# A change to a kernel

A Trainium2 kernel in raw Bass. Each change is traced through the code before it is run; then its result is given, and at the end why.

## The inputs

The reference program's inputs, by name, type and shape:

~~~text
x: float32 [4, 256, 256]
ctx_2048: float32 [4, 256, 256]
L0_ffn_gate_w: float32 [64, 256]
L0_ffn_e_bias: float32 [64]
L0_ffn_gate_proj: float32 [64, 176, 256]
L0_ffn_up_proj: float32 [64, 176, 256]
L0_ffn_down_proj: float32 [64, 256, 176]
L0_ffn_shared_gate_w: float32 [352, 256]
L0_ffn_shared_up_w: float32 [352, 256]
L0_ffn_shared_down_w: float32 [256, 352]
~~~

## The kernel

This version passes the check below. Parts that the changes do not touch are left out, as marked.

~~~python
import concourse.bass as bass
from concourse import mybir
from contextlib import ExitStack
def xattn_moe_kernel(
    nc: bass.Bass,
    x: bass.AP,
    ctx_kn: bass.AP,
    gate_kn: bass.AP,
    e_bias: bass.AP,
    w_gu: bass.AP,
    w_down: bass.AP,
    ws_gu: bass.AP,
    ws_down: bass.AP,
    xs: bass.AP,
# ... lines 15 to 21 stand in the diff
    P = 128
    H = x.shape[2]
    T = P * x.shape[1]
    E = gate_kn.shape[2]
    I = w_down.shape[1]
    GU = 2 * I
    C = T // P
    KB = H // P
    BATCH = ctx_kn.shape[1] // KB
    CPB = C // BATCH
# ... lines 32 to 38 stand in the diff
    SW = [min(P, IS - a) for a in range(0, IS, P)]
    NS = len(SW)
    TH = T // 2
    assert E & (E - 1) == 0
    assert I0 <= P and I % 2 == 0
    MAX_SLOTS = (T * TOPK + E * (P - 1)) // P
    R = 4
    LAST = 4
    CL = C // LAST
    BLOCK = 8
    QUADS = -(-MAX_SLOTS // R)
# ... lines 50 to 58 stand in the diff
    with ctx:
        def sb(name, shape, dt=fp32):
            return ctx.enter_context(nc.sbuf_tensor(name, shape, dt))
        def sem(name):
            return ctx.enter_context(nc.semaphore(name))
        ident = sb("ident", [P, P])
        ident_bf = sb("ident_bf", [P, P], bf16)
# ... lines 66 to 68 left out
        before_f = sb("before_f", [E, E])
# ... lines 70 to 75 left out
        ones_f = sb("ones_f", [P, P])
# ... lines 77 to 83 stand in the diff
        top_col = sb("top_col", [TOPK, 1])
        rank_quads = sb("rank_quads", [1, TOPK])
        rank_tab = sb("rank_tab", [1, TOPK], i32)
        xc = sb("xc", [P, C * H + BATCH * KB * H])
        x_sb = xc[:, 0:C * H].rearrange("p (c h) -> p c h", c=C)
# ... lines 89 to 99 left out
        early = sb("early", [P, 3 * C * H])
# ... lines 101 to 121 left out
        HALF_C = BATCH * KB * H // 2
        early_t = sb("early_t", [P, 4 * H])
# ... lines 124 to 130 stand in the diff
        gtop = sb("gtop", [P, C * NGROUP, 8])
# ... lines 132 to 139 left out
        mask_bf = sb("mask_bf", [P, C, E], bf16)
        wsum = sb("wsum", [P, C])
# ... lines 142 to 148 stand in the diff
        cum_col = sb("cum_col", [E, 2])
        begin_col = sb("begin_col", [E, 2])
# ... lines 151 to 168 stand in the diff
        quads_f = sb("quads_f", [1, 2])
        last_used = sb("last_used", [1, 1])
        s_silu = early[:, 3 * C * H - 2 * TH:3 * C * H].rearrange("p (b t) -> p b t", b=2)
# ... lines 172 to 174 left out
        fin = x1
# ... lines 176 to 181 stand in the diff
        gu_lo = sb("gu_lo", [P, 2, KB * GU], fp32r)
# ... lines 183 to 194 stand in the diff
        ld_c, ld_gate, ld_bias, ld_sh = (sem(n) for n in ("ld_c", "ld_gate", "ld_bias", "ld_sh"))
        cqs_ok, dqq_ok, qs_ok, qv_ok = (sem(n) for n in ("cqs_ok", "dqq_ok", "qs_ok", "qv_ok"))
        made = sem("made")
        dve = sem("dve")
        ln_var, ln_std = sem("ln_var"), sem("ln_std")
        camax_ok, camaxT_ok, cmx_v, cmx_ok, cbc_ok = (sem(n) for n in ("camax_ok", "camaxT_ok", "cmx_v", "cmx_ok", "cbc_ok"))
        cv_ok, cq_ok, t_ok, tx_ok = (sem(n) for n in ("cv_ok", "cq_ok", "t_ok", "tx_ok"))
        shift_ok, ln_ok = sem("shift_ok"), sem("ln_ok")
        xq_ok, xqT_ps, xqT_ok, att_ps, att_used = (sem(n) for n in ("xq_ok", "xqT_ps", "xqT_ok", "att_ps", "att_used"))
        xf_ok, xfT_ps, xfT_ok, logit_ps, score_ok = (sem(n) for n in ("xf_ok", "xfT_ps", "xfT_ok", "logit_ps", "score_ok"))
        mask_ok, cnt_ps, cnt_ok, pre_ps, off_ps, ntl_ok, cum_ps, before_ok = (
# ... lines 206 to 211 stand in the diff
            sem(n) for n in ("sh_gu", "sh_act", "sh_up", "sh_int", "sh_int_v", "sh_out", "sh_fin"))
# ... lines 213 to 223 stand in the diff
            sem(n) for n in ("rT_ps", "rT_ok", "gu_ps", "silu_ok", "inter_ok", "iT_ps", "iT_ok", "out_ps", "y_ok"))
# ... lines 225 to 236 stand in the diff
                    with eng.Fori(first, first + BLOCK, 2) as pair:
                        for n in range(2):
# ... lines 239 to 244 stand in the diff
            eng.dma_start(d_ring[:, r, :, :], w_down[bass.ds(e, 1), :, :].rearrange("a (s p) h -> p (a s) h", p=I0)).then_inc(d_in[r], 16)
        def quads_of(eng):
# ... lines 247 to 256 stand in the diff
            v.wait_ge(sh_out, c + 1)
            v.tensor_tensor(fin[:, c, :], OB[c % 2][:, 0:H], x1[:, c, :], ALU.add).then_inc(sh_fin, 1)
        def rows_high(act, b):
            act.activation(r_hi[:, b, :, :], XT[b][:, 0:H].rearrange("p (k t) -> p k t", k=KB), ACT.Copy).then_inc(rhi_ok, 1)
        def number(eng, register):
# ... lines 262 to 268 stand in the diff
        def weights_high(act, nth, b):
            act.activation(gu_hi[:, b:b + 1, :], gu_ring[:, bass.ds(nth % R, 1), :], ACT.Copy).then_inc(ghi_ok, 1)
        def weights_low(v, nth, b, count):
            v.wait_ge(ghi_ok, count)
            v.tensor_tensor(gu_lo[:, b:b + 1, :], gu_ring[:, bass.ds(nth % R, 1), :], gu_hi[:, b:b + 1, :].bitcast(fp32),
                            ALU.subtract).then_inc(glo_ok, 1)
# ... lines 275 to 295 left out
        def _(sp):
            for h in range(2):
                sp.dma_start(x_sb[:, h * HC:(h + 1) * HC, :], x[:, h * HC:(h + 1) * HC, :]).then_inc(ld_x[h], 16)
            sp.dma_start(c_sb[:, :, :], ctx_kn).then_inc(ld_c, 16)
            sp.dma_start(gate_sb[:, :, :], gate_kn).then_inc(ld_gate, 16)
            sp.dma_start(bias_sb[:, :], e_bias.partition_broadcast(P)).then_inc(ld_bias, 16)
            sp.dma_start(sgu_sb[:, :, :], ws_gu).then_inc(ld_sh, 16)
            full = IS // P * P
# ... lines 304 to 314 stand in the diff
            def first_slot(n):
                return sp.value_load(first_tab[0:1, bass.ds(n, 1)], min_val=1, max_val=MAX_SLOTS)
            def announce(loaded, place, loads, there):
                sp.wait_ge(loaded[place], loads * 16)
                sp.sem_inc(there, 1)
# ... lines 320 to 337 left out
            quads = quads_of(sp)
            sp.wait_ge(glo_ok, first)
            load_gu(sp, e, 0)
            with sp.Fori(0, E // R - 1) as i:
                with sp.If(i < rings):
                    e, first = used_expert(i * R + R), first_slot(i * R + 1)
                    for r in range(R):
# ... lines 345 to 348 left out
                        sp.wait_ge(out_ps, first)
                        load_down(sp, e, r)
                        announce(d_in, (r - 1) % R, i + (1 if r == 0 else 2), down_there)
# ... lines 352 to 357 stand in the diff
            sp.wait_ge(done, 16 * LAST)
        @block.gpsimd
        def _(pool):
            steps = [0]
            def step(ins):
                steps[0] += 1
                ins.then_inc(made, 1)
            def cut(t, pattern, mult, op, fill):
                pool.affine_select(out=t, in_=t, compare_op=op, fill=fill, base=0, pattern=pattern,
                                   channel_multiplier=mult).then_inc(made, 1)
                steps[0] += 1
            step(pool.memset(ident[:, :], 0.0))
            step(pool.memset(ident_bf[:, :], 0.0))
            step(pool.memset(tri_bf[:, :], 1.0))
# ... lines 372 to 381 stand in the diff
            step(pool.iota(iota_row[:, :], pattern=[[1, COLS]], base=0, channel_multiplier=0,
                           allow_small_or_imprecise_dtypes=True))
            step(pool.iota(window_end[:, :], pattern=[[P, COLS]], base=P, channel_multiplier=0,
                           allow_small_or_imprecise_dtypes=True))
# ... lines 386 to 395 left out
            for u in range(POOL_UNITS):
# ... lines 397 to 399 left out
                pool.tensor_tensor(s_int[0:w, u, :], s_silu[0:w, u % 2, :], s_up[0:w, u % 2, :], ALU.mult).then_inc(sh_int, 1)
# ... lines 401 to 431 stand in the diff
            act.activation(std[:, :], var_e[:, :], ACT.Sqrt).then_inc(ln_std, 1)
# ... lines 433 to 467 left out
            for h in range(2):
                for b in range(h * HC // 2, (h + 1) * HC // 2):
                    act.wait_ge(xfT_ps, b + 1)
                    act.activation(xfT[:, :, 2 * b * P:(2 * b + 2) * P].rearrange("p k (c t) -> p c k t", t=P),
                                   bank[XF_BANK[b]][:, :].rearrange("p (c k t) -> p c k t", c=2, k=KB), ACT.Copy).then_inc(xfT_ok, 1)
# ... lines 473 to 475 left out
                act.activation(scores[:, h * HC:(h + 1) * HC, :], bank[LOGIT_BANK[h]][:, 0:HC * E].rearrange(
# ... lines 477 to 504 stand in the diff
            act.wait_ge(gu_ps, 1)
            act.activation(silu[:, 0, :], GB[0][:, 0:I], ACT.Silu).then_inc(silu_ok, 1)
            nth = number(act, first_nths[2])
# ... lines 508 to 517 stand in the diff
                    act.activation(iT[:, r % 2, :, :], IT[r % 2][0:I0, 0:2 * P].rearrange("p (s t) -> p s t", s=2),
# ... lines 519 to 541 stand in the diff
        @block.vector
        def _(v):
            made_by = [0]
            def step(ins):
                made_by[0] += 1
                ins.then_inc(dve, 1)
            def settle():
                v.wait_ge(dve, made_by[0])
# ... lines 550 to 577 left out
            def scales(src, floor, mul, div, to):
                step(v.tensor_scalar(div[:, :], src, floor, None, ALU.max))
                settle()
                step(v.reciprocal(mul[:, :], div[:, :]))
# ... lines 582 to 588 stand in the diff
                    step(v.bn_stats(stats[:, c, :], x_sb[:, c, :]))
# ... lines 590 to 714 left out
            step(v.scalar_tensor_tensor(early_key[:, :], each, most[:, FIRST_OF_MOST:FIRST_OF_MOST + 1], early_key[:, :], ALU.is_ge, ALU.subtract))
            v.wait_ge(cnt_ok, 1)
            step(v.tensor_scalar(ntl[:, :], cnt[:, :], 1.0 / P, (P - 1.0) / P - HALF, ALU.mult, ALU.add))
            settle()
# ... lines 719 to 734 stand in the diff
            settle()
            step(v.scalar_tensor_tensor(key[:, :, :], pos[:, :, :], 1.0, mask_bf[:, :, :], ALU.add, ALU.mult))
            settle()
            for c in range(C):
                step(v.max(pos8[:, c, :], key[:, c, :]))
            settle()
            v.tensor_scalar(sidx[:, :, :], pos8[:, :, :], -1.0, None, ALU.add).then_inc(place_ok, 1)
# ... lines 742 to 748 stand in the diff
            step(v.tensor_tensor(begin_col[:, :], bank[1][0:E, CUM:CUM + 2], nh_bf[:, :], ALU.subtract))
            step(v.tensor_scalar(quads_f[:, 0:1], bank[1][0:1, TOTAL:TOTAL + 1], 1.0 / R, (R - 1.0) / R - 0.375, ALU.mult, ALU.add))
            settle()
            v.tensor_scalar(slot_ge[:, :], iota_row[0:E, :], cum_col[:, 0:1], None, ALU.is_ge).then_inc(ge_ok, 1)
# ... lines 753 to 766 stand in the diff
            step(v.tensor_scalar(quads_f[:, 1:2], nth_ps[:, COLS - 1:COLS], 1.0 / R, (R - 1.0) / R - 0.375 - 1.0, ALU.mult, ALU.add))
# ... lines 768 to 793 stand in the diff
            v.wait_ge(top_ps, 1)
            v.tensor_reduce(top_col[:, :], bank[0][0:TOPK, TURN:TURN + P], X, ALU.max).then_inc(max_ok, 1)
            vector_out(v, 2)
            v.wait_ge(max_ps, 1)
            step(v.tensor_scalar(rank_quads[:, :], bank[0][0:1, TOP_ROW:TOP_ROW + TOPK], 1.0 / QROWS, -(QROWS + 1) / (2.0 * QROWS), ALU.mult, ALU.add))
            vector_out(v, 3)
# ... lines 800 to 806 stand in the diff
                vector_out(v, c)
# ... lines 808 to 810 left out
            quads = quads_of(v)
            experts, nths = four_registers(v, "v_expert"), four_registers(v, "v_nth")
            load_quad(v, experts + nths, 0, EXPERT, NTH)
            for f in range(2):
                v.wait_ge(rT_ps, f + 1)
# ... lines 816 to 824 stand in the diff
                    expert = number(v, experts[r])
# ... lines 826 to 847 stand in the diff
            pe.wait_ge(camax_ok, 1)
            pe.transpose(bank[0][0:16, 0:P], camax[:, :], ident[:, :]).then_inc(camaxT_ok, 1)
            pe.wait_ge(cmx_ok, 1)
            pe.matmul(bank[1][:, 0:16], ones_f[0:16, :], cdiag[:, :], start=True, stop=True).then_inc(cbc_ok, 1)
            for h in range(2):
                pe.wait_ge(xq_ok, h + 1)
                to = bank[2 + h][:, :].bitcast(bf16).rearrange("p (c k t) -> p c k t", c=HC, k=KB)
                for c in range(HC):
                    for k in range(KB):
                        ins = pe.transpose(to[:, c, k, :], xq[:, h * HC + c, k * P:(k + 1) * P], ident_bf[:, :])
# ... lines 858 to 881 left out
            def shared_gate_up(u):
# ... lines 883 to 888 left out
                for which in range(2):
                    for k in range(KB):
                        at = which * IS + s * P
                        ins = pe.matmul(bank[4 + which - 2 * (u % 2)][0:SW[s], :], sgu_sb[:, k, at:at + SW[s]],
                                        xfT[:, k, h * TH:(h + 1) * TH], start=(k == 0), stop=(k == KB - 1))
                ins.then_inc(sh_gu, 1)
            def shared_down(c):
                h, at = c // HC, (c % HC) * P
# ... lines 897 to 901 left out
                for s in range(NS):
                    ins = pe.matmul(OB[c % 2][:, 0:H], s_int[0:SW[s], h * NS + s, at:at + P], sd_sb[0:SW[s], s, :],
                                    start=(s == 0), stop=(s == NS - 1))
                ins.then_inc(sh_out, 1)
# ... lines 906 to 911 stand in the diff
                ins.then_inc(cnt_ps, 1)
                for c in range(C):
                    for d in range(c + 1):
                        ins = pe.matmul(bank[0][:, c * E:(c + 1) * E], (tri_bf if d == c else ones_bf)[:, :], mask_bf[:, d, :],
                                        start=(d == 0), stop=(d == c))
# ... lines 917 to 933 stand in the diff
                    for t, (weight, beyond) in enumerate(terms):
                        ins = pe.matmul(bank[1][0:1, a:a + n], weight, beyond[:, :], start=(t == 0), stop=(t == len(terms) - 1))
                ins.then_inc(slot_ps, 1)
            def needs():
                pe.wait_ge(need_ok, 1)
                pe.matmul(bank[0][0:1, NEED:NEED + COLS], ones_f[0:TOPK, 0:1], window_ge[:, :], start=True, stop=True).then_inc(need_ps, 1)
            def tops():
                pe.wait_ge(top_ok, 1)
                pe.transpose(bank[0][0:TOPK, TURN:TURN + P], rank_top[:, :], ident[:, :]).then_inc(top_ps, 1)
            def top_row():
                pe.wait_ge(max_ok, 1)
                pe.matmul(bank[0][0:1, TOP_ROW:TOP_ROW + TOPK], top_col[:, :], ident[0:TOPK, 0:TOPK], start=True, stop=True).then_inc(max_ps, 1)
# ... lines 946 to 954 left out
            shared_gate_up(UNITS - 2)
            cumulate()
# ... lines 957 to 962 stand in the diff
            for c in range(2, C):
# ... lines 964 to 966 left out
            def turn_rows(r, b):
                for k in range(KB):
                    ins = pe.transpose(XT[b][:, k * P:(k + 1) * P], rows[:, r, k * P:(k + 1) * P], ident[:, :])
                ins.then_inc(rT_ps, 1)
            def gate_up(b):
                parts = [(gu, r, k) for k in range(KB) for gu, r in ((gu_hi, r_hi), (gu_lo, r_hi), (gu_hi, r_lo))]
                for s, (gu, r, k) in enumerate(parts):
                    ins = pe.matmul(GB[b][:, 0:GU], r[:, b, k, :], gu[:, b, k * GU:(k + 1) * GU],
# ... lines 975 to 987 left out
            def quad(i, odd, pair):
                for r in range(R):
                    b = r % 2
                    place = odd * R + r + 2
                    pe.wait_ge(row_in[place % RING], pair * 8 + (16 if place < RING else 32))
                    turn_rows(place % RING, b)
                    pe.wait_ge(inter_ok, i * R + (r + 1))
                    for s in range(2):
                        ins = pe.transpose(IT[b][0:I0, s * P:(s + 1) * P], inter[:, b, s * I0:(s + 1) * I0], ident[:, :])
                    ins.then_inc(iT_ps, 1)
                    pe.wait_ge(glo_ok, i * R + (r + 2))
                    pe.wait_ge(rT_ok, i * R + (r + 2))
                    gate_up((r + 1) % 2)
                    nth = number(pe, nths[r])
                    place = bass.ds(nth % R, 1)
                    pe.wait_ge(down_there, (nth & (E - 1)) + 1)
                    if r == R - 1:
                        pe.load(nths, nth_tab[0:1, bass.ds(i * R + R, R)])
                    pe.wait_ge(iT_ok, i * R + (r + 1))
                    for s in range(2):
# ... lines 1008 to 1013 stand in the diff
    import concourse.bacc as bacc
# ... lines 1015 to 1023 left out
    xs = arr(x)
# ... lines 1025 to 1030 left out
    host = {
# ... lines 1032 to 1038 left out
        "ws_down": arr(L0_ffn_shared_down_w).T,
    }
    host = {k: np.ascontiguousarray(v) for k, v in host.items()}
# ... lines 1042 to 1049 stand in the diff
    return r.results[0]["out"].transpose(1, 0, 2).reshape(b, s, h)
~~~

## The check

Each version is built for the chip and then run in the instruction-level simulator with its race detector on. The run must end, and the outputs must be finite and agree with the reference within bounds. A version can fail by a data race, a semaphore race, a deadlock, NaN or inf, wrong values, a read of memory that it has not written, or a refusal by the build. The simulator fills memory that was never written with NaN and refuses most reads of bytes that still belong to an earlier tile.

## Change 1, to the kernel above

~~~diff
--- before.py
+++ after.py
@@ -15,7 +15,7 @@
     ys: bass.AP,
     out: bass.AP,
 ):
-    fp32, fp32r, bf16, fp16, i32 = mybir.dt.float32, mybir.dt.float32r, mybir.dt.bfloat16, mybir.dt.float16, mybir.dt.int32
+    fp32, fp32r, bf16, i32, u8 = mybir.dt.float32, mybir.dt.float32r, mybir.dt.bfloat16, mybir.dt.int32, mybir.dt.uint8
     ALU = mybir.AluOpType
     ACT = mybir.ActivationFunctionType
     X = mybir.AxisListType.X
@@ -32,7 +32,9 @@
     HC = C // 2
     TOPK, NGROUP, TOPG = 8, 8, 4
     GSZ = E // NGROUP
-    ROW = H + E
+    TAIL = E // 4 + 1
+    ROW = H + E + TAIL
+    RANKS, BASE = 4 * (H + E), ROW - 1
     LN_EPS, FP8_MAX, ACT_EPS, W_EPS, SCALE = 1e-5, 448.0, 1e-4, 1e-6, 2.5
     I0 = I // 2
     IS = ws_down.shape[0]
@@ -50,9 +52,14 @@
     RING = 2 * R
     AHEAD = 5
     COLS = R * (QUADS + 1) + AHEAD
-    ROWS = T * TOPK
+    Y_QUADS = 6
+    YRING = Y_QUADS * R
+    CREDIT = 16 * Y_QUADS
     QROWS = R * P
-    FILLS = QUADS * R // C
+    FILLS = QUADS * R // RING + 1
+    PLANES_ON_PE = 3
+    UNCHOSEN = 1.0 * TOPK
+    PAD_TAIL = 3.0 + 64.25 * 2.0 ** -14
     HALF = 127.0 / 256.0
     ROUND = 1.5 * 2.0 ** 23
     ctx = ExitStack()
@@ -77,7 +84,9 @@
         tie = sb("tie", [P, NGROUP, NGROUP])
         iota_row = sb("iota_row", [P, COLS])
         window_end = sb("window_end", [TOPK, COLS])
-        no_row = sb("no_row", [P, ROW])
+        own_apart = sb("own_apart", [E, E])
+        rank_by = sb("rank_by", [E, E], bf16)
+        maskT = sb("maskT", [E, T], bf16)
         rank_low = sb("rank_low", [P, TOPK])
         low_col = sb("low_col", [TOPK, 1])
         rank_top = sb("rank_top", [P, TOPK])
@@ -124,7 +133,8 @@
         xqT = early_t[:, :].bitcast(bf16).rearrange("p (c k t) -> p c k t", c=C, k=KB)
         x1 = sb("x1", [P, C, H])
         xw = sb("xw", [P, C, ROW])
-        xf, cw = xw[:, :, 0:H], xw[:, :, H:ROW]
+        xf, cw = xw[:, :, 0:H], xw[:, :, H:H + E]
+        xw_ranks = xw[:, :, :].bitcast(u8)[:, :, RANKS:RANKS + E]
         xfT = sb("xfT", [P, KB, T])
         scores = sb("scores", [P, C, E])
         choice = sb("choice", [P, C, E])
@@ -142,7 +152,6 @@
         winv = sb("winv", [P, C])
         cnt = sb("cnt", [E, P])
         ntl = sb("ntl", [E, P])
-        excess = sb("excess", [E, P])
         nh_bf = sb("nh_bf", [E, 2], bf16)
         has = sb("has", [E, 1])
         offset = sb("offset", [P, E])
@@ -151,18 +160,16 @@
         pos = sb("pos", [P, C, E])
         key = sb("key", [P, C, E])
         pos8 = sb("pos8", [P, C, 8])
-        yos8 = sb("yos8", [P, C, 8])
         sidx = sb("sidx", [P, C, 8], i32)
-        yidx = sb("yidx", [P, C, 8], i32)
+        home = sb("home", [P, YRING], i32)
         slot_ge = sb("slot_ge", [E, COLS])
         used_ge = sb("used_ge", [E, E + 1])
         slot_from = sb("slot_from", [E, COLS])
         used_from = sb("used_from", [E, E + 1])
-        window = sb("window", [TOPK, COLS])
         window_ge = sb("window_ge", [TOPK, COLS])
         nth_tab = sb("nth_tab", [1, COLS], i32)
-        start_tab = sb("start_tab", [1, 2, AHEAD], i32)
-        quad_tab = sb("quad_tab", [1, QUADS + 1, 4, R], i32)
+        start_tab = sb("start_tab", [1, AHEAD], i32)
+        quad_tab = sb("quad_tab", [1, QUADS + 1, 3, R], i32)
         used_tab = sb("used_tab", [1, E + 1], i32)
         first_tab = sb("first_tab", [1, E + 1], i32)
         sizes = sb("sizes", [1, 2], i32)
@@ -176,6 +183,7 @@
         gu_ring = early_c[:, 0:R * KB * GU].rearrange("p (r n) -> p r n", r=R)
         d_ring = sb("d_ring", [I0, R, 2, H])
         rows = sb("rows", [P, RING, ROW])
+        rows_u8 = rows[:, :, :].bitcast(u8)
         r_hi = sb("r_hi", [P, 2, KB, P], fp32r)
         r_lo = sb("r_lo", [P, 2, KB, P], fp32r)
         gu_hi = sb("gu_hi", [P, 2, KB * GU], fp32r)
@@ -183,12 +191,13 @@
         silu = early_t[:, 0:2 * I].rearrange("p (b i) -> p b i", b=2)
         inter = early_t[:, 2 * I:4 * I].rearrange("p (b i) -> p b i", b=2)
         iT = early_c[0:I0, R * KB * GU:R * KB * GU + 4 * P].rearrange("p (b s t) -> p b s t", b=2, s=2)
-        y = sb("y", [P, 2, R, H])
         PLANE = C * H
+        y = early[:, 0:YRING * H].rearrange("p (r h) -> p r h", r=YRING)
         s_int_f = s_int[:, :, :].rearrange("p u t -> p (u t)")
-        late = sb("late", [P, PLANE])
-        homes = [(early, 3), (xc, 2), (late, 1), (s_int_f, 1)]
-        back = [home[:, n * PLANE:(n + 1) * PLANE].rearrange("p (c h) -> p c h", c=C) for home, count in homes for n in range(count)] + [xf]
+        late = sb("late", [P, 2 * PLANE])
+        homes = [(late, 2), (xc, 2), (s_int_f, 1)]
+        back = [place[:, n * PLANE:(n + 1) * PLANE].rearrange("p (c h) -> p c h", c=C) for place, count in homes for n in range(count)]
+        back += [xfT[:, :, :].rearrange("p k t -> p (k t)").rearrange("p (c h) -> p c h", c=C), xf, back[0]]
         bank = [ctx.enter_context(nc.psum_tensor(f"bank{b}", [P, 512], fp32)) for b in range(8)]
         XT, GB, IT, OB = bank[0:2], bank[2:4], bank[4:6], bank[6:8]
         ld_x = [sem(f"ld_x{h}") for h in range(2)]
@@ -206,6 +215,8 @@
             sem(n) for n in ("mask_ok", "cnt_ps", "cnt_ok", "pre_ps", "off_ps", "ntl_ok", "cum_ps", "before_ok"))
         pos_ok, place_ok, home_ok, low_ok, need_ok, need_ps = (
             sem(n) for n in ("pos_ok", "place_ok", "home_ok", "low_ok", "need_ok", "need_ps"))
+        turned_ps, turned_ok, rank_by_ok, rank_ps, rank_ok = (
+            sem(n) for n in ("turned_ps", "turned_ok", "rank_by_ok", "rank_ps", "rank_ok"))
         ge_ok, slot_ps, regs_ok = (sem(n) for n in ("ge_ok", "slot_ps", "regs_ok"))
         cw_ok = sem("cw_ok")
         sh_gu, sh_act, sh_up, sh_int, sh_int_v, sh_out, sh_fin = (
@@ -213,11 +224,11 @@
         rank_st = [sem(f"rank_st{n}") for n in range(2)]
         filled = sem("filled")
         ranks_in = sem("ranks_in")
-        pool_go, act_go = sem("pool_go"), sem("act_go")
+        act_go = sem("act_go")
         row_in = [sem(f"row_in{r}") for r in range(RING)]
         gu_in = [sem(f"gu_in{r}") for r in range(R)]
         d_in = [sem(f"d_in{r}") for r in range(R)]
-        y_st = sem("y_st")
+        y_back = [sem(f"y_back{r}") for r in range(R)]
         gu_there, down_there = sem("gu_there"), sem("down_there")
         rhi_ok, ghi_ok, glo_ok = sem("rhi_ok"), sem("ghi_ok"), sem("glo_ok")
         rT_ps, rT_ok, gu_ps, silu_ok, inter_ok, iT_ps, iT_ok, out_ps, y_ok = (
@@ -225,12 +236,12 @@
         back_in = [sem(f"back_in{k}") for k in range(TOPK - 1)]
         final_in = [sem(f"final_in{a}") for a in range(LAST)]
         top_ok, top_ps, max_ok, max_ps, ranks_ok = (sem(n) for n in ("top_ok", "top_ps", "max_ok", "max_ps", "ranks_ok"))
-        y_sum, done = sem("y_sum"), sem("done")
+        pe_sum, y_sum, done = sem("pe_sum"), sem("y_sum"), sem("done")
         block = ctx.enter_context(nc.Block())
         ATT_BANK = [4, 5, 6, 7, 0, 1, 2, 3]
         XF_BANK = [4, 5, 0, 1]
         LOGIT_BANK = [6, 7]
-        MADE = 19
+        MADE = 22
         def loop_over_quads(eng, quads, quad):
             with eng.Fori(0, QUADS, BLOCK) as first:
                 with eng.If(first < quads):
@@ -239,6 +250,12 @@
                             i = (pair + n).with_bounds(min_val=0, max_val=QUADS - 1)
                             with eng.If(i < quads):
                                 quad(i, n, pair)
+        def loop_over_y(eng, quads, quad):
+            with eng.Fori(0, -(-QUADS // Y_QUADS) * Y_QUADS, Y_QUADS) as first:
+                for n in range(Y_QUADS):
+                    i = (first + n).with_bounds(min_val=0, max_val=QUADS - 1)
+                    with eng.If(first + n < quads):
+                        quad(i, n, first)
         def load_gu(eng, e, r):
             eng.dma_start(gu_ring[:, r, :], w_gu[bass.ds(e, 1), :, :].rearrange("a p n -> (a p) n")).then_inc(gu_in[r], 16)
         def load_down(eng, e, r):
@@ -247,10 +264,10 @@
             return eng.value_load(sizes[0:1, 0:1], min_val=1, max_val=QUADS)
         SLOT_ROWS = [(0, COLS), (COLS, COLS), (2 * COLS, E + 1), (2 * COLS + E + 1, E + 1)]
         assert 2 * COLS + 2 * (E + 1) <= 512
-        LOW, DELTA = H, H + P
+        LOW = H
         EACH, CNT, OFF, CUM, TOTAL = 0, E, E + P, 2 * E + P, 2 * E + P + 2
         FIRST_OF_MOST, LAST_OF_EARLY, LEAST_OF_MOST = 0, 3, 7
-        WINDOW, NEED, TURN, TOP_ROW = 0, COLS, 2 * COLS, 2 * COLS + P
+        NEED, TURN, TOP_ROW = 0, COLS, COLS + P
         UNITS = 2 * NS
         POOL_UNITS = 4
         def vector_out(v, c):
@@ -262,7 +279,7 @@
             return eng.snap(register, min_val=0, max_val=E - 1)
         def four_registers(eng, name):
             return [eng.alloc_register(f"{name}{r}") for r in range(R)]
-        EXPERT, NTH, START, WAITED = range(4)
+        EXPERT, NTH, WAITED = range(3)
         def load_quad(eng, registers, quad, first, last):
             part = quad_tab[0:1, bass.ds(quad, 1), first:last + 1, :]
             eng.load(registers, part.rearrange("p q a r -> p (q a r)"))
@@ -304,11 +321,9 @@
             sp.dma_start(sd_sb[:, 0:IS // P, :], ws_down[0:full, :].rearrange("(s p) h -> p s h", p=P)).then_inc(ld_sh, 16)
             sp.dma_start(sd_sb[0:IS - full, IS // P, :], ws_down[full:IS, :]).then_inc(ld_sh, 16)
             sp.wait_ge(made, MADE)
-            zeros = ys[QROWS:(QUADS + 1) * QROWS, :].rearrange("(a p r) h -> a p (r h)", p=P, r=C)
+            pads = xs[:, :].rearrange("(a r p) n -> a p r n", p=P, r=RING)
             for a in range(FILLS):
-                sp.dma_start(zeros[a, :, :], late[:, :]).then_inc(filled, 16)
-            for n in range(2):
-                sp.dma_start(xs[ROWS + n * (P // 2):ROWS + (n + 1) * (P // 2), :], no_row[n * (P // 2):(n + 1) * (P // 2), :]).then_inc(y_st, 16)
+                sp.dma_start(pads[a, :, :, :], rows[:, :, :]).then_inc(filled, 16)
             sp.wait_ge(regs_ok, 1)
             def used_expert(n):
                 return sp.value_load(used_tab[0:1, bass.ds(n, 1)], min_val=0, max_val=E - 1)
@@ -352,6 +367,20 @@
                         e, first = e_next, first_next
             announce(gu_in, 0, rings + 2, gu_there)
             announce(d_in, R - 1, rings + 1, down_there)
+            sp.wait_ge(ranks_ok, 1)
+            for k in range(TOPK):
+                at = TOPK - 1 - k
+                complete = sp.value_load(rank_tab[0:1, at:at + 1], min_val=CREDIT + 16, max_val=16 * QUADS + CREDIT)
+                for r in range(R):
+                    sp.wait_ge(y_back[r], complete)
+                plane = ys[k * T:(k + 1) * T, :].rearrange("(p c) h -> p c h", c=C)
+                if k < TOPK - 1:
+                    sp.dma_start(back[k], plane).then_inc(back_in[k], 16)
+                else:
+                    sp.wait_ge(pe_sum, 1)
+                    for a in range(LAST):
+                        cs = slice(a * CL, (a + 1) * CL)
+                        sp.dma_start(back[k][:, cs, :], plane[:, cs, :]).then_inc(final_in[a], 16)
             for a in range(LAST):
                 sp.wait_ge(y_sum, a + 1)
                 sp.dma_start(out[:, a * CL:(a + 1) * CL, :], fin[:, a * CL:(a + 1) * CL, :]).then_inc(done, 16)
@@ -372,10 +401,14 @@
             step(pool.memset(tie[:, :, :], 1.0))
             step(pool.memset(ones_bf[:, :], 1.0))
             step(pool.memset(ones_f[:, :], 1.0))
-            step(pool.memset(no_row[:, :], 0.0))
-            step(pool.memset(late[:, :], 0.0))
+            step(pool.memset(rows[:, :, 0:H + E], 0.0))
+            step(pool.memset(rows[:, :, H + E:ROW], PAD_TAIL))
+            step(pool.memset(own_apart[:, :], UNCHOSEN))
+            step(pool.iota(xw[:, :, BASE], pattern=[[1, C]], base=-T * TOPK * (TOPK - 1), channel_multiplier=C,
+                           allow_small_or_imprecise_dtypes=True))
             pool.wait_ge(made, steps[0])
             cut(ident[:, :], [[-1, P]], 1, ALU.not_equal, 1.0)
+            cut(own_apart[:, :], [[-1, E]], 1, ALU.not_equal, 0.0)
             cut(ident_bf[:, :], [[-1, P]], 1, ALU.not_equal, 1.0)
             cut(tri_bf[:, :], [[1, P]], -1, ALU.is_gt, 0.0)
             cut(tie[:, :, :], [[1, NGROUP], [-1, NGROUP]], 0, ALU.is_gt, 0.0)
@@ -401,31 +434,34 @@
             def rank_stored(k):
                 pool.wait_ge(rank_st[k % 2], (k // 2 + 1) * C * 16)
                 pool.sem_inc(ranks_in, 1)
+            for r in range(R):
+                pool.sem_inc(y_back[r], CREDIT)
             pool.wait_ge(xf_ok, C)
             pool.wait_ge(cw_ok, 1)
             pool.wait_ge(place_ok, 1)
+            pool.wait_ge(rank_ok, 1)
+            pool.wait_ge(filled, FILLS * 16)
             for k in range(TOPK):
                 at = TOPK - 1 - k
                 for c in range(C):
                     pool.indirect_dma_start(
                         out=xs, out_offset=bass.IndirectOffsetOnAxis(ap=sidx[:, c, at:at + 1], axis=0),
-                        in_=xw[:, c, :], in_offset=None, bounds_check=ROWS - 1, oob_is_err=True).then_inc(rank_st[k % 2], 16)
+                        in_=xw[:, c, :], in_offset=None, bounds_check=MAX_SLOTS * P - 1, oob_is_err=True).then_inc(rank_st[k % 2], 16)
                     if k > 0 and c == HC - 1:
                         rank_stored(k - 1)
             rank_stored(TOPK - 1)
-            pool.wait_ge(ranks_ok, 1)
-            pool.wait_ge(home_ok, 1)
-            for k in range(TOPK):
-                at = TOPK - 1 - k
-                stored = pool.value_load(rank_tab[0:1, at:at + 1], min_val=64, max_val=16 * QUADS + 64)
-                pool.wait_ge(y_st, stored)
-                pool.sem_inc(pool_go, 1)
-                for c in range(C):
-                    arrived = back_in[k] if k < TOPK - 1 else final_in[c // CL]
+            pool.wait_ge(regs_ok, 1)
+            quads = quads_of(pool)
+            def quad(i, n, first):
+                for r in range(R):
+                    place = n * R + r
+                    pool.wait_ge(y_back[r], i * 16 + CREDIT)
+                    pool.wait_ge(home_ok, i * R + (r + 1))
+                    pool.wait_ge(y_ok, i * R + (r + 1))
                     pool.indirect_dma_start(
-                        out=back[k][:, c, :], out_offset=None, in_=ys,
-                        in_offset=bass.IndirectOffsetOnAxis(ap=yidx[:, c, at:at + 1], axis=0),
-                        bounds_check=(QUADS + 1) * QROWS - 1, oob_is_err=True).then_inc(arrived, 16)
+                        out=ys, out_offset=bass.IndirectOffsetOnAxis(ap=home[:, place:place + 1], axis=0),
+                        in_=y[:, place, :], in_offset=None, bounds_check=TOPK * T - 1, oob_is_err=False).then_inc(y_back[r], 16)
+            loop_over_y(pool, quads, quad)
         @block.scalar
         def _(act):
             act.wait_ge(ln_var, 1)
@@ -477,28 +513,30 @@
                     "p (c e) -> p c e", c=HC), ACT.Sigmoid).then_inc(score_ok, 1)
             for u in range(UNITS):
                 shared_gate(act, u)
+                if u == UNITS - 3:
+                    act.wait_ge(turned_ps, 1)
+                    act.activation(maskT[:, :], bank[6][0:E, :].bitcast(bf16), ACT.Copy).then_inc(turned_ok, 1)
+                    act.wait_ge(rank_ps, 1)
+                    act.activation(xw_ranks, bank[6][:, :].rearrange("p (c e) -> p c e", c=C), ACT.Copy).then_inc(rank_ok, 1)
             def load_rows(start, waited, place):
-                start = act.snap(start, min_val=0, max_val=ROWS)
                 act.wait_ge(ranks_in, (act.snap(waited, min_val=0, max_val=TOPK - 1) & (TOPK - 1)) + 1)
-                act.dma_start(rows[:, place, :], xs[bass.ds(start, P), :]).then_inc(row_in[place], 16)
+                act.dma_start(rows[:, place, :], xs[start, :]).then_inc(row_in[place], 16)
             act.wait_ge(regs_ok, 1)
             quads = quads_of(act)
-            nths, starts, waiteds = ([four_registers(act, f"act_{n}{odd}_") for odd in range(2)] for n in ("nth", "start", "waited"))
+            nths, waiteds = ([four_registers(act, f"act_{n}{odd}_") for odd in range(2)] for n in ("nth", "waited"))
             first_nths = four_registers(act, "act_first_nth")
-            first_starts = [act.alloc_register(f"act_first_start{n}") for n in range(AHEAD)]
             first_waiteds = [act.alloc_register(f"act_first_waited{n}") for n in range(AHEAD)]
             act.load(first_nths, nth_tab[0:1, 0:R])
-            act.load(first_starts + first_waiteds, start_tab[:, :, :].rearrange("p a n -> p (a n)"))
-            for what, registers in ((NTH, nths), (START, starts), (WAITED, waiteds)):
+            act.load(first_waiteds, start_tab[:, :])
+            for what, registers in ((NTH, nths), (WAITED, waiteds)):
                 for odd in range(2):
                     load_quad(act, registers[odd], odd, what, what)
-            act.wait_ge(filled, FILLS * 16)
             for f in range(2):
                 nth = number(act, first_nths[f])
                 act.wait_ge(gu_there, (nth & (E - 1)) + 1)
                 weights_high(act, nth, f)
             for f in range(2):
-                load_rows(first_starts[f], first_waiteds[f], f)
+                load_rows(slice(f * P, (f + 1) * P), first_waiteds[f], f)
             for f in range(2):
                 act.wait_ge(rT_ps, f + 1)
                 rows_high(act, f)
@@ -508,10 +546,7 @@
             act.wait_ge(gu_there, (nth & (E - 1)) + 1)
             weights_high(act, nth, 0)
             for f in range(2, AHEAD):
-                load_rows(first_starts[f], first_waiteds[f], f)
-            def store_quad(quad, half):
-                act.dma_start(ys[bass.ds(quad * QROWS, QROWS), :].rearrange("(r p) h -> p r h", p=P),
-                              y[:, half, :, :].rearrange("p a r h -> p (a r) h")).then_inc(y_st, 16)
+                load_rows(slice(f * P, (f + 1) * P), first_waiteds[f], f)
             def quad(i, odd, pair):
                 for r in range(R):
                     act.wait_ge(iT_ps, i * R + (r + 1))
@@ -519,23 +554,16 @@
                                    ACT.Copy).then_inc(iT_ok, 1)
                     act.wait_ge(rT_ps, i * R + (r + 3))
                     rows_high(act, r % 2)
-                    if r:
-                        what, registers = ((NTH, nths), (START, starts), (WAITED, waiteds))[r - 1]
+                    if r in (1, 2):
+                        what, registers = ((NTH, nths), (WAITED, waiteds))[r - 1]
                         load_quad(act, registers[1 - odd], i + 1, what, what)
                     nth = number(act, nths[odd][r])
                     act.wait_ge(gu_there, (nth & (E - 1)) + 1)
                     act.wait_ge(gu_ps, i * R + (r + 2))
                     act.activation(silu[:, (r + 1) % 2, :], GB[(r + 1) % 2][:, 0:I], ACT.Silu).then_inc(silu_ok, 1)
                     weights_high(act, nth, (r + 1) % 2)
-                    load_rows(starts[odd][r], waiteds[odd][r], (odd * R + r + AHEAD) % RING)
-                    if r == 0:
-                        act.wait_ge(y_st, i * 16 + 32)
-                        act.wait_ge(y_ok, i * R + 1)
-                        store_quad(i, slice(1 - odd, 2 - odd))
+                    load_rows(bass.ds(i * QROWS + (r + AHEAD) * P, P), waiteds[odd][r], (odd * R + r + AHEAD) % RING)
             loop_over_quads(act, quads, quad)
-            act.wait_ge(y_st, quads * 16 + 32)
-            act.wait_ge(y_ok, quads * R + 1)
-            store_quad(quads, bass.ds((quads + 1) % 2, 1))
             for place in range(RING):
                 act.wait_ge(row_in[place], ((quads * R + (RING + R - place)) // RING) * 16)
                 act.sem_inc(act_go, 1)
@@ -582,7 +610,6 @@
                 settle()
                 v.tensor_scalar(mul[:, :], mul[:, :], FP8_MAX, None, ALU.mult).then_inc(to, 1)
                 v.tensor_scalar(div[:, :], div[:, :], 1.0 / FP8_MAX, None, ALU.mult).then_inc(to, 1)
-            v.memset(y[:, 1, :, :], 0.0).then_inc(y_ok, 1)
             for h in range(2):
                 v.wait_ge(ld_x[h], 16)
                 for c in range(h * HC, (h + 1) * HC):
@@ -719,16 +746,17 @@
             step(v.scalar_tensor_tensor(order_key[:, :], early_key[:, :], 2.0 * T, base_key[:, :], ALU.mult, ALU.add))
             step(v.tensor_scalar(winv[:, :], winv[:, :], SCALE, None, ALU.mult))
             settle()
+            step(v.tensor_scalar(ntl[:, :], ntl[:, :], ROUND, ROUND, ALU.add, ALU.subtract))
             v.tensor_scalar(before_f[:, :], order_key[:, 0:E], order_key[:, E:E + 1], None, ALU.is_gt).then_inc(before_ok, 1)
-            step(v.tensor_scalar(ntl[:, :], ntl[:, :], ROUND, ROUND, ALU.add, ALU.subtract))
-            settle()
+            settle()
+            v.wait_ge(before_ok, 1)
+            v.tensor_tensor(rank_by[:, :], before_f[:, :], own_apart[:, :], ALU.add).then_inc(rank_by_ok, 1)
             v.tensor_tensor(cw, cw, winv[:, :].unsqueeze(2).to_broadcast([P, C, E]), ALU.mult).then_inc(cw_ok, 1)
             step(v.tensor_scalar(has[:, :], ntl[:, 0:1], 1.0, None, ALU.min))
-            v.wait_ge(before_ok, 1)
             v.tensor_tensor(trie_bf[:, :], before_f[:, :], ident[0:E, 0:E], ALU.add).then_inc(ntl_ok, 1)
             v.wait_ge(pre_ps, 1)
             v.wait_ge(off_ps, 1)
-            step(v.tensor_copy(offset[:, :], bank[1][:, OFF:OFF + E]))
+            step(v.tensor_scalar(offset[:, :], bank[1][:, OFF:OFF + E], float(P), None, ALU.mult))
             settle()
             step(v.tensor_tensor(pos[:, :, :], bank[0][:, :].rearrange("p (c e) -> p c e", c=C),
                                  offset[:, :].unsqueeze(1).to_broadcast([P, C, E]), ALU.add))
@@ -742,7 +770,7 @@
             v.tensor_reduce(rank_low[:, :], pos8[:, :, :].rearrange("p c k -> p k c"), X, ALU.min).then_inc(low_ok, 1)
             v.tensor_copy(nh_bf[:, 0:1], ntl[:, 0:1]).then_inc(ntl_ok, 1)
             v.tensor_copy(nh_bf[:, 1:2], has[:, :]).then_inc(ntl_ok, 1)
-            v.scalar_tensor_tensor(excess[:, :], ntl[:, :], float(P), cnt[:, :], ALU.mult, ALU.subtract).then_inc(ntl_ok, 1)
+            v.tensor_reduce(rank_top[:, :], pos8[:, :, :].rearrange("p c k -> p k c"), X, ALU.max).then_inc(top_ok, 1)
             shared_mult(v, UNITS - 2)
             v.wait_ge(cum_ps, 1)
             step(v.tensor_copy(cum_col[:, :], bank[1][0:E, CUM:CUM + 2]))
@@ -753,14 +781,10 @@
             v.tensor_scalar(used_ge[:, :], iota_row[0:E, 0:E + 1], cum_col[:, 1:2], None, ALU.is_ge).then_inc(ge_ok, 1)
             v.tensor_scalar(slot_from[:, :], iota_row[0:E, :], begin_col[:, 0:1], None, ALU.is_ge).then_inc(ge_ok, 1)
             v.tensor_scalar(used_from[:, :], iota_row[0:E, 0:E + 1], begin_col[:, 1:2], None, ALU.is_ge).then_inc(ge_ok, 1)
-            step(v.tensor_tensor(pos[:, :, :], pos[:, :, :],
-                                 bank[7][:, DELTA:DELTA + E].unsqueeze(1).to_broadcast([P, C, E]), ALU.add))
             step(v.tensor_reduce(low_col[:, :], bank[7][0:TOPK, LOW:LOW + P], X, ALU.min))
+            settle()
+            v.tensor_scalar(window_ge[:, :], window_end[:, :], low_col[:, 0:1], None, ALU.is_ge).then_inc(need_ok, 1)
             v.wait_ge(slot_ps, 1)
-            step(v.tensor_tensor(window[:, :], window_end[:, :], bank[0][0:TOPK, WINDOW:WINDOW + COLS], ALU.subtract))
-            settle()
-            v.tensor_scalar(window_ge[:, :], window[:, :], low_col[:, 0:1], None, ALU.is_ge).then_inc(need_ok, 1)
-            step(v.scalar_tensor_tensor(key[:, :, :], pos[:, :, :], 1.0, mask_bf[:, :, :], ALU.add, ALU.mult))
             expert_ps, nth_ps, used_ps, first_ps = (bank[1][0:1, a:a + n] for a, n in SLOT_ROWS)
             quad_of = lambda row, lead: row[:, lead:lead + R * (QUADS + 1)].rearrange("p (q r) -> p q r", r=R)
             step(v.tensor_scalar(last_used[:, :], nth_ps[:, COLS - 1:COLS], -1.0, None, ALU.add))
@@ -768,26 +792,15 @@
             step(v.tensor_scalar(quad_tab[:, :, EXPERT, :], quad_of(expert_ps, 0), E - 1.0, None, ALU.min))
             step(v.tensor_scalar(used_tab[:, :], used_ps, E - 1.0, None, ALU.min))
             step(v.tensor_copy(first_tab[:, :], first_ps))
-            step(v.tensor_scalar(quad_tab[:, :, START, :], quad_of(window[0:1, :], AHEAD), -float(P), float(ROWS), ALU.add, ALU.min))
-            step(v.tensor_scalar(start_tab[:, 0, :], window[0:1, 0:AHEAD], -float(P), float(ROWS), ALU.add, ALU.min))
             settle()
             step(v.tensor_scalar(quad_tab[:, :, NTH, :], quad_of(nth_ps, 3), last_used[:, 0:1], None, ALU.min))
             step(v.tensor_scalar(nth_tab[:, :], nth_ps, last_used[:, 0:1], None, ALU.min))
             step(v.tensor_scalar(sizes[:, :], quads_f[:, :], ROUND, ROUND, ALU.add, ALU.subtract))
             v.wait_ge(need_ps, 1)
             step(v.tensor_scalar(quad_tab[:, :, WAITED, :], quad_of(bank[0][0:1, NEED:NEED + COLS], AHEAD), -1.0, None, ALU.add))
-            step(v.tensor_scalar(start_tab[:, 1, :], bank[0][0:1, NEED:NEED + AHEAD], -1.0, None, ALU.add))
-            settle()
-            for c in range(C):
-                ins = v.max(yos8[:, c, :], key[:, c, :])
-                if c == 0:
-                    ins.then_inc(regs_ok, 1)
-                else:
-                    step(ins)
-            v.wait_ge(regs_ok, 1)
-            settle()
-            v.tensor_scalar(yidx[:, :, :], yos8[:, :, :], QROWS - 1.0, None, ALU.add).then_inc(home_ok, 1)
-            v.tensor_reduce(rank_top[:, :], yos8[:, :, :].rearrange("p c k -> p k c"), X, ALU.max).then_inc(top_ok, 1)
+            step(v.tensor_scalar(start_tab[:, :], bank[0][0:1, NEED:NEED + AHEAD], -1.0, None, ALU.add))
+            settle()
+            v.sem_inc(regs_ok, 1)
             shared_mult(v, UNITS - 1)
             for c in range(2):
                 vector_out(v, c)
@@ -800,7 +813,7 @@
             settle()
             step(v.tensor_scalar(rank_quads[:, :], rank_quads[:, :], ROUND, ROUND, ALU.add, ALU.subtract))
             settle()
-            v.tensor_scalar(rank_tab[:, :], rank_quads[:, :], 16.0, 64.0, ALU.mult, ALU.add).then_inc(ranks_ok, 1)
+            v.tensor_scalar(rank_tab[:, :], rank_quads[:, :], 16.0, 1.0 * CREDIT, ALU.mult, ALU.add).then_inc(ranks_ok, 1)
             first_nths = four_registers(v, "v_first_nth")
             v.load(first_nths, nth_tab[0:1, 0:R])
             for c in range(HC, C):
@@ -816,9 +829,9 @@
                 rows_low(v, f, f + 1)
             combine(v, 0, 1)
             weights_low(v, number(v, first_nths[2]), 0, 3)
-            def quad(i, odd, pair):
+            def quad(i, n, first):
                 for r in range(R):
-                    place = odd * R + r
+                    place, y_place = n % 2 * R + r, n * R + r
                     v.wait_ge(rT_ps, i * R + (r + 3))
                     rows_low(v, r % 2, i * R + (r + 3))
                     combine(v, (r + 1) % R, i * R + (r + 2))
@@ -826,22 +839,23 @@
                     nth = number(v, nths[r])
                     if r == R - 1:
                         load_quad(v, experts + nths, i + 1, EXPERT, NTH)
+                    v.wait_ge(y_back[r], i * 16 + 16)
+                    v.tensor_scalar(home[:, y_place:y_place + 1], rows_u8[:, place, bass.ds(expert + RANKS, 1)], float(T),
+                                    rows[:, place, BASE:BASE + 1], ALU.mult, ALU.add).then_inc(home_ok, 1)
                     v.wait_ge(out_ps, i * R + (r + 1))
-                    if r == 0:
-                        v.wait_ge(y_st, i * 16 + 32)
-                    v.tensor_scalar(y[:, odd, r, :], OB[r % 2][:, 0:H], rows[:, place, bass.ds(expert + H, 1)], None,
+                    v.tensor_scalar(y[:, y_place, :], OB[r % 2][:, 0:H], rows[:, place, bass.ds(expert + H, 1)], None,
                                     ALU.mult).then_inc(y_ok, 1)
                     weights_low(v, nth, (r + 1) % 2, i * R + (r + 4))
-            loop_over_quads(v, quads, quad)
+            loop_over_y(v, quads, quad)
             v.wait_ge(sh_fin, C)
-            for k in range(TOPK - 1):
-                v.wait_ge(back_in[k], C * 16)
+            for k in range(PLANES_ON_PE, TOPK - 1):
+                v.wait_ge(back_in[k], 16)
                 step(v.tensor_tensor(fin[:, :, :], fin[:, :, :], back[k], ALU.add))
                 settle()
             for a in range(LAST):
                 cs = slice(a * CL, (a + 1) * CL)
-                v.wait_ge(final_in[a], CL * 16)
-                v.tensor_tensor(fin[:, cs, :], fin[:, cs, :], back[TOPK - 1][:, cs, :], ALU.add).then_inc(y_sum, 1)
+                v.wait_ge(pe_sum, a + 2)
+                v.tensor_tensor(fin[:, cs, :], fin[:, cs, :], bank[a][:, :].rearrange("p (c h) -> p c h", c=CL), ALU.add).then_inc(y_sum, 1)
         @block.tensor
         def _(pe):
             pe.wait_ge(made, MADE)
@@ -906,6 +920,9 @@
             def counts():
                 pe.wait_ge(mask_ok, 2)
                 for c in range(C):
+                    ins = pe.transpose(bank[6][0:E, :].bitcast(bf16)[:, c * P:(c + 1) * P], mask_bf[:, c, :], ident_bf[:, :])
+                ins.then_inc(turned_ps, 1)
+                for c in range(C):
                     pe.matmul(bank[1][0:E, EACH:EACH + E], ones_bf[:, 0:E], mask_bf[:, c, :], start=(c == 0), stop=(c == C - 1))
                 for c in range(C):
                     ins = pe.matmul(bank[1][0:E, CNT:CNT + P], mask_bf[:, c, :], ones_bf[:, :], start=(c == 0), stop=(c == C - 1))
@@ -917,17 +934,20 @@
                 ins.then_inc(pre_ps, 1)
                 pe.wait_ge(cnt_ok, 1)
                 pe.wait_ge(before_ok, 1)
-                pe.matmul(bank[1][:, OFF:OFF + E], cnt[:, :], before_f[:, :], start=True, stop=True).then_inc(off_ps, 1)
+                pe.matmul(bank[1][:, OFF:OFF + E], ntl[:, :], before_f[:, :], start=True, stop=True).then_inc(off_ps, 1)
+                pe.wait_ge(turned_ok, 1)
+                pe.wait_ge(rank_by_ok, 1)
+                for c in range(C):
+                    ins = pe.matmul(bank[6][:, c * E:(c + 1) * E], maskT[:, c * P:(c + 1) * P], rank_by[:, :], start=True, stop=True)
+                ins.then_inc(rank_ps, 1)
             def cumulate():
-                pe.wait_ge(ntl_ok, 4)
+                pe.wait_ge(ntl_ok, 3)
                 pe.matmul(bank[1][0:E, CUM:CUM + 2], trie_bf[:, :], nh_bf[:, :], start=True, stop=True)
                 pe.matmul(bank[1][0:1, TOTAL:TOTAL + 1], nh_bf[:, 0:1], ones_bf[0:E, 0:1], start=True, stop=True)
-                pe.matmul(bank[7][:, DELTA:DELTA + E], excess[:, :], before_f[:, :], start=True, stop=True)
                 pe.wait_ge(low_ok, 1)
                 pe.transpose(bank[7][0:TOPK, LOW:LOW + P], rank_low[:, :], ident[:, :]).then_inc(cum_ps, 1)
             def slot_experts():
                 pe.wait_ge(ge_ok, 4)
-                pe.matmul(bank[0][0:TOPK, WINDOW:WINDOW + COLS], excess[:, 0:TOPK], slot_ge[:, :], start=True, stop=True)
                 rows_of = (((numbers[:, 0:1], slot_from), (numbers[:, 1:2], slot_ge)), ((has[:, 0:1], slot_ge),),
                            ((numbers[:, 0:1], used_from), (numbers[:, 1:2], used_ge)), ((ntl[:, 0:1], used_ge),))
                 for (a, n), terms in zip(SLOT_ROWS, rows_of):
@@ -957,6 +977,7 @@
             slot_experts()
             needs()
             shared_gate_up(UNITS - 1)
+            pe.wait_ge(rank_ok, 1)
             for c in range(2):
                 shared_down(c)
             tops()
@@ -1008,6 +1029,19 @@
                         ins = pe.matmul(OB[b][:, 0:H], iT[:, b, s, :], d_ring[:, place, s, :], start=(s == 0), stop=(s == 1))
                     ins.then_inc(out_ps, 1)
             loop_over_quads(pe, quads, quad)
+            pe.wait_ge(rT_ok, quads * R + 2)
+            pe.wait_ge(inter_ok, quads * R + 1)
+            def add_on_pe(a, plane, k):
+                return pe.matmul(bank[a][:, :], ident[:, :], plane[:, a * CL:(a + 1) * CL, :], start=(k == 0), stop=(k == TOPK - 1))
+            for k in range(PLANES_ON_PE):
+                pe.wait_ge(back_in[k], 16)
+                for a in range(LAST):
+                    ins = add_on_pe(a, back[k], k)
+                if k == 0:
+                    ins.then_inc(pe_sum, 1)
+            for a in range(LAST):
+                pe.wait_ge(final_in[a], 16)
+                add_on_pe(a, back[TOPK - 1], TOPK - 1).then_inc(pe_sum, 1)
 def kernel(x, ctx_2048, L0_ffn_gate_w, L0_ffn_e_bias, L0_ffn_gate_proj, L0_ffn_up_proj, L0_ffn_down_proj,
            L0_ffn_shared_gate_w, L0_ffn_shared_up_w, L0_ffn_shared_down_w):
     import numpy as np
@@ -1042,8 +1076,8 @@
     nc = bacc.Bacc("TRN2", target_bir_lowering=False, num_devices=1)
     fp32 = mybir.dt.float32
     ins = [nc.dram_tensor(k, v.shape, mybir.dt.from_np(v.dtype), kind="ExternalInput").ap() for k, v in host.items()]
-    xs = nc.dram_tensor("xs", (8 * t + 128, h + e), fp32).ap()
-    ys = nc.dram_tensor("ys", (16896, h), fp32).ap()
+    xs = nc.dram_tensor("xs", (136 * 128, h + e + e // 4 + 1), fp32).ap()
+    ys = nc.dram_tensor("ys", (8 * t, h), fp32).ap()
     out = nc.dram_tensor("out", (128, t // 128, h), fp32, kind="ExternalOutput").ap()
     xattn_moe_kernel(nc, *ins, xs, ys, out)
     r = run_bass_kernel_spmd(nc, [host], core_ids=[0])
~~~

### Trace

1. The diff, in order.
 - Dtypes: `u8` in, `fp16` out. `ROW` gains `TAIL`; `RANKS`, `BASE`, `YRING`, `CREDIT` and `PAD_TAIL` appear.
 - Buffers: `no_row`, `excess`, `yos8`, `yidx`, `window` go; `own_apart`, `rank_by`, `maskT`, `home` come; `y` moves into `early`; `late` doubles; `back` is rebuilt.
 - Semaphores: `y_st` and `pool_go` become `y_back[r]`; `turned_*`, `rank_*`, `pe_sum` are added; `MADE` becomes 22.
 - SP: fills `xs` with pad rows and reads the planes of `ys` at the end.
 - Pool: new constants; scatters `y` into `ys`, replacing the gathers.
 - Act: copies `maskT` and the ranks from bank 6; `store_quad` goes.
 - Vector: slots aligned to 128, `home` computed, `rank_tab` on a new base.
 - PE: turns masks, counts ranks in bank 6, sums planes in banks 0 to 3.
 - Host: new `xs` and `ys` shapes.

2. Shapes. `bank[0]` split as "p (c e)" over 512 and the XF banks as c=2 with `KB` fit C=8, E=64, KB=2, H=256, T=1024. Then `MAX_SLOTS` is 16320//128 = 127, QUADS 32, `FILLS` 17, and 17*8 = 136 matches `xs` of 136*128 rows. ROW = 256+64+17 = 337; rank bytes are 1280..1343, and `BASE` is word 336 at byte 1344. These are disjoint and inside the row.

3. Does `MADE` agree? Two steps go (`no_row`, `late`). Five come: two memsets of `rows`, `own_apart`, the iota, and one cut. 19-2+5 = 22, so the constant is right.

4. Are the rank bytes right? `own_apart` is 8 off the diagonal and 0 on it. For a chosen expert the sum over eight chosen ones is 56 plus the number before it, 56..63. `home` is then rank*1024 - 57344 + 8p + c, which is rank*T + token. An unchosen expert gives at least 64, so at least 8192, beyond `TOPK * T - 1`. The pad word 3.0 + 64.25*2^-14 is 0x40400000 + 0x4040, so every byte is 64; pads land at about 65539 and are dropped by `oob_is_err=False`.

5. Pads and `rows`. Could Act overwrite `rows` while the fill DMA still reads it? Pool does `pool.wait_ge(filled, FILLS * 16)` before the scatters, and Act waits on `ranks_in`, raised only after them. That chain also orders pad writes before the `xs` reads. The rank bytes in `xw` reach the scatter through `pool.wait_ge(rank_ok, 1)`.

6. Offsets. The OFF matmul now reads `ntl`, whose rounding increments `dve` while PE waits only for `before_ok` from the following Vector instruction. The Trainium skill's PSUM page calls the Vector queue strict FIFO, with updates firing at completion; it does not state in so many words that a later completion covers an earlier write. This stays a lesser open point. The window test `window_end >= low_col` uses pos+1 against 128(j+1), which is right for aligned slots.

7. Bank 6. The mask transposes fill [64, 1024] bf16, one bank exactly. Act copies them and raises `turned_ok`; PE waits for it before the rank matmuls; Act copies the result and raises `rank_ok`; PE waits for that before `shared_down` writes `OB[0]`, which is bank 6. The place of these calls among the gate-ups is in left-out lines 946 to 954.

8. The y ring. `YRING * H` = 6144 = `3 * C * H`, so it fits `early`. Pool adds 96 to each `y_back[r]`. At quad i Vector waits for 16i+16; the previous user, quad i-6, finishes at 96+16(i-5) = 16i+16. For i=0 and i=5 the thresholds are 16 and 96, met by the credit. Pool waits for 16i+96 before its next store on r, so one store per semaphore is in flight. After the store of quad q, the count is 96+16(q+1).

9. Loops. `loop_over_y` reaches first+n = 35, but `If(first + n < quads)` excludes the excess, and n%2 equals i%2 because first is even.

10. The end of SP. It loads `complete` from `rank_tab` and waits for `y_back[r]` to reach it. Is that the count after the last quad of the rank?
 - The unchanged line gives top/512 - 513/1024, rounded. top = 1 gives -0.499, so 0; top = 512 gives 0.499, so 0; top = 513 gives 0.501, so 1. With top = pos+1 this is q, the index of the last quad holding the rank, counted from 0.
 - `rank_tab` is then 16q + 96. Step 8 needs 96+16(q+1) = 16q + 112.
 - The declared bound `min_val=CREDIT + 16` is 112, while q=0 yields 96. The bound agrees with 112 as the base, the written constant does not.
 - Before the change the constant was 64: 32 from the pad stores, plus two stores for the shifted block of quad q. The new layout has no shifted block and needs credit plus one store; the change keeps only the credit.

11. Does something else order the last quad's scatter before the plane read? For k=7, at=0, the largest position of all belongs to rank 7 of its token, so q is the last quad and its scatter writes plane 7. SP also waits for `pe_sum` 1, raised by PE after its own loop, `rT_ok`, `inter_ok` and `back_in[0]`. None of these follow Vector's last `y` write or Pool's last indirect DMAs; PE has only finished issuing the last `out_ps` matmul. The earlier `announce` waits concern weight loads. So `plane` is read with the last quad's four stores unordered. The same gap exists for each earlier rank at its own last quad. The DMA page says that a DMA reading what an earlier one wrote needs that DMA's full completion count; here the threshold is one store short.

12. PE sum. Banks 0 to 3 are reused after `rT_ok` 4*quads+2 and `inter_ok` 4*quads+1, matching the totals of turns and combines. `back[7]` is `back[0]`, guarded by `pe_sum` 1; Vector waits for a+2. Consistent. SBUF growth is small: `late` grows 8 KiB and the old `y` frees 8 KiB.

13. Forecast. The certain fault is the threshold of step 10: DRAM `ys` is read by SP while indirect stores of the rank's last quad are unordered with it, on every schedule. A late store would also leave unwritten NaN rows in the read, but the unordered accesses are what the race detector should meet first. The ordering point in step 6 ranks below.

Verdict before the run: it fails with a data race (chance of passing: 5 in 100).

### Result

The version failed with a data race.

~~~text
PsumBankConflict: PSUM bank conflict (core 0): PE WRITE(bank0) and the earlier DVE READ(bank0) both use PSUM bank 0, partitions 0-31, and nothing orders them: the earlier instruction is DVE instruction #256 and engine PE is only synchronized with DVE instructions through #246.
Prior Instruction I-2189 : DVE TensorScalarPtr out=[dt.int32@start_tab_set:[[5, 1], [1, 5]]] in=[dt.float32@bank0_set:[[512, 1], [1, 5]], -1] op0=AluOpType.add reverse0=False op1=AluOpType.bypass reverse1=False apply_transpose=False is_tensor_scalar_addr=False is_scalar_tensor_tensor=False is_tensor_tensor_scan=False negate_second_output=False  update:S[dve]++1
Current Instruction I-3492 :  PE Matmult wait:S[top_ok]>=1 out=[dt.float32@bank0_set+137:[[512, 8], [1, 128]]] in=[dt.float32@ident_set:[[128, 128], [1, 128]], dt.float32@rank_top_set:[[8, 128], [1, 8]]] start_tensor_calc=True stop_tensor_calc=True is_transpose=True tile_size=(128, 32) tile_position=(0, 0)  update:S[top_ps]++1
~~~

## Trying a fix

The message pairs PE's transpose in `tops()`, which writes bank 0 from column 137 (`TURN` = `COLS` = 137) after `top_ok` 1, with DVE instruction #256, the `start_tab` read of bank 0. PE is ordered only behind DVE #246. The change moved the `rank_top` reduction, and with it `top_ok`, ahead of the `low_col` work; it formerly followed `regs_ok`. So `top_ok` no longer covers the `WAITED` and `start_tab` reads of the `NEED` columns, which share the bank with `TURN`. Disjoint columns do not help. PE has to wait until those reads end. `regs_ok` is raised after their `settle()`, so a wait in `tops()` suffices and leaves the early reduction alone. Separately, steps 10 and 11 hold: `rank_tab` is one store short, 96 + 16q against 112 + 16q, so its constant must be `CREDIT + 16.0`.

~~~diff
--- before.py
+++ after.py
@@ -814,5 +814,5 @@
             step(v.tensor_scalar(rank_quads[:, :], rank_quads[:, :], ROUND, ROUND, ALU.add, ALU.subtract))
             settle()
-            v.tensor_scalar(rank_tab[:, :], rank_quads[:, :], 16.0, 1.0 * CREDIT, ALU.mult, ALU.add).then_inc(ranks_ok, 1)
+            v.tensor_scalar(rank_tab[:, :], rank_quads[:, :], 16.0, CREDIT + 16.0, ALU.mult, ALU.add).then_inc(ranks_ok, 1)
             first_nths = four_registers(v, "v_first_nth")
             v.load(first_nths, nth_tab[0:1, 0:R])
@@ -960,4 +960,5 @@
             def tops():
                 pe.wait_ge(top_ok, 1)
+                pe.wait_ge(regs_ok, 1)
                 pe.transpose(bank[0][0:TOPK, TURN:TURN + P], rank_top[:, :], ident[:, :]).then_inc(top_ps, 1)
             def top_row():
~~~

`regs_ok` follows every DVE read of bank 0 at `NEED`, and Vector needs nothing from `tops()` before raising it, so the wait closes the conflict without a cycle. The larger `rank_tab` peaks at 16*31 + 112 = 608, the declared maximum, and equals the last count that `y_back[r]` reaches, so SP does not hang. The remaining risk is a further fault in left-out lines, such as the reuse of `early` by `y` or of `xfT` by a plane. Chance of passing: 72 in 100.

The patched version stopped with an error in the simulator.

~~~text
RuntimeError: Attempt to update semaphore #186 y_back0 in software dma but it must start at 0 and instead its value is 96
~~~

### A second try, on top of the first

The bank 0 conflict no longer stops the run; a fault that it hid now shows. A software DMA's semaphore must start at 0, yet `y_back0` holds 96 when Pool's first `indirect_dma_start` on it is to update it: `pool.sem_inc(y_back[r], CREDIT)` put `CREDIT` = 16*6 there. The first patch kept that credit in `rank_tab`. A repair must leave `y_back[r]` to the stores alone. Pool's wait becomes 16i, and SP's count for quad q becomes 16q + 16. Vector's 16i + 16 - 96 would be negative for i < 5, so the credit moves to a compute semaphore, `y_free`. It starts at 5*4 = 20, and Pool adds 1 at each row after its `y_back[r]` wait. Vector's threshold 4i + r + 1 then requires Pool's wait of quad i-5, which proves the store of quad i-6 complete.

~~~diff
--- before.py
+++ after.py
@@ -55,5 +55,5 @@
     Y_QUADS = 6
     YRING = Y_QUADS * R
-    CREDIT = 16 * Y_QUADS
+    CREDIT = (Y_QUADS - 1) * R
     QROWS = R * P
     FILLS = QUADS * R // RING + 1
@@ -230,4 +230,5 @@
         d_in = [sem(f"d_in{r}") for r in range(R)]
         y_back = [sem(f"y_back{r}") for r in range(R)]
+        y_free = sem("y_free")
         gu_there, down_there = sem("gu_there"), sem("down_there")
         rhi_ok, ghi_ok, glo_ok = sem("rhi_ok"), sem("ghi_ok"), sem("glo_ok")
@@ -371,5 +372,5 @@
             for k in range(TOPK):
                 at = TOPK - 1 - k
-                complete = sp.value_load(rank_tab[0:1, at:at + 1], min_val=CREDIT + 16, max_val=16 * QUADS + CREDIT)
+                complete = sp.value_load(rank_tab[0:1, at:at + 1], min_val=16, max_val=16 * QUADS)
                 for r in range(R):
                     sp.wait_ge(y_back[r], complete)
@@ -435,6 +436,5 @@
                 pool.wait_ge(rank_st[k % 2], (k // 2 + 1) * C * 16)
                 pool.sem_inc(ranks_in, 1)
-            for r in range(R):
-                pool.sem_inc(y_back[r], CREDIT)
+            pool.sem_inc(y_free, CREDIT)
             pool.wait_ge(xf_ok, C)
             pool.wait_ge(cw_ok, 1)
@@ -456,5 +456,6 @@
                 for r in range(R):
                     place = n * R + r
-                    pool.wait_ge(y_back[r], i * 16 + CREDIT)
+                    pool.wait_ge(y_back[r], i * 16)
+                    pool.sem_inc(y_free, 1)
                     pool.wait_ge(home_ok, i * R + (r + 1))
                     pool.wait_ge(y_ok, i * R + (r + 1))
@@ -814,5 +815,5 @@
             step(v.tensor_scalar(rank_quads[:, :], rank_quads[:, :], ROUND, ROUND, ALU.add, ALU.subtract))
             settle()
-            v.tensor_scalar(rank_tab[:, :], rank_quads[:, :], 16.0, CREDIT + 16.0, ALU.mult, ALU.add).then_inc(ranks_ok, 1)
+            v.tensor_scalar(rank_tab[:, :], rank_quads[:, :], 16.0, 16.0, ALU.mult, ALU.add).then_inc(ranks_ok, 1)
             first_nths = four_registers(v, "v_first_nth")
             v.load(first_nths, nth_tab[0:1, 0:R])
@@ -840,5 +841,5 @@
                     if r == R - 1:
                         load_quad(v, experts + nths, i + 1, EXPERT, NTH)
-                    v.wait_ge(y_back[r], i * 16 + 16)
+                    v.wait_ge(y_free, i * R + (r + 1))
                     v.tensor_scalar(home[:, y_place:y_place + 1], rows_u8[:, place, bass.ds(expert + RANKS, 1)], float(T),
                                     rows[:, place, BASE:BASE + 1], ALU.mult, ALU.add).then_inc(home_ok, 1)
~~~

Each `y_back[r]` now starts at 0 and rises only by Pool's stores, one in flight per semaphore. `y_free` is raised by Pool alone in program order, so its uncounted increments follow the counted ones. Quads 0 to 4 pass on the credit, and quad 5 needs only Pool's entry to quad 0, so no cycle arises. One more semaphore is taken. The risk is a later fault, since the y loops and plane sums have not been shown to run cleanly. Chance of passing: 77 in 100.

The patched version passed the check.

The passing run confirms the edits together, not `rank_tab`'s new base or `y_free` alone; the patched version was not run on a chip. It cures the faults and keeps the direct scatters into `ys`. It gives up the overlap of `tops()` with the table reads, and Vector now also follows Pool's row order through one `y_free`. The second message itself asks only for a start at 0; that `y_back[r]` is left to the stores alone rests on the DMA page's rule below. The second try says that quad 5 needs "only Pool's entry to quad 0"; row r of quad 5 needs Pool to have reached row r of quad 0, and so to have issued the stores of the rows before it. Those wait only for `home` and `y` writes of quad 0, so there is still no cycle.

## Why change 1 failed

The Trainium skill's PSUM page says that a TensorE write and a VectorE read of one bank and quadrant at once raise `PSUM_COLLISION`, disjoint columns included. Before the change `rank_top` was reduced behind `v.wait_ge(regs_ok, 1)`, so `top_ok` itself carried that order. A chip is exposed whenever the two overlap in time (not run).

The second rule is the DMA page's: dedicate a semaphore to DMAs and have it at 0 at first DMA use; the start at 0 is what the second message demands of a software DMA's semaphore. Before the change the semaphores of Pool's indirect DMAs, `rank_st`, `back_in` and `final_in`, got no printed `sem_inc`, and `y_st` was raised from 0 by its stores.

The trace in hindsight. The outcome was foretold from another cause than the one that the run reported. No step examined the moved `top_ok`; step 1 omits it, and step 7 follows only bank 6. Step 13 is false: "what the race detector should meet first" was the `ys` read, but the run stopped on bank 0. Step 8 counts the credit on `y_back[r]` without asking whether an indirect DMA's semaphore may start above 0; the second run refused it. Step 10's fault recounts as real: q = 0 gave 96, while the first store completed at 112. No run shows it alone, and the patched version mends it by counting 16q + 16 without the credit. Step 6's doubt stays open for a chip: the checks got past that matmul without a complaint. Step 7's placing rested on left-out lines.

To carry over. When a semaphore's increment moves earlier in an engine's program, list every PSUM access that used to precede it, and check that the waiting engine's accesses to the same bank and quadrant, other columns included, are still ordered behind those. Keep a starting credit off any semaphore that a software DMA updates.
